# A change to a kernel

A Trainium2 kernel in raw Bass. Each change is traced through the code before it is run; then its result is given, and at the end why.

## The inputs

From the reference program:

~~~python
kernel_name = 'mk_perceiver_d2_seqx_r4_9c1bb4'
~~~

The reference program's inputs, by name, type and shape:

~~~text
x: float32 [1, 256, 512]
ctx_2048: float32 [1, 4096, 512]
mask_BxS2_bk0: bool [1, 4096]
L0_attn_wq: float32 [512, 512]
L0_attn_wk: float32 [512, 512]
L0_attn_wv: float32 [512, 512]
L0_attn_wo: float32 [512, 512]
L0_ffn_gate_w: float32 [32, 512]
L0_ffn_w11: float32 [32, 256, 512]
L0_ffn_w33: float32 [32, 256, 512]
L0_ffn_w22: float32 [32, 512, 256]
L0_ffn_sw1: float32 [512, 512]
L0_ffn_sw2: float32 [512, 512]
L0_ffn_sw3: float32 [512, 512]
L1_attn_Wq: float32 [2048, 512]
L1_attn_bq: float32 [2048]
L1_attn_Wk: float32 [512, 512]
L1_attn_bk: float32 [512]
L1_attn_Wv: float32 [512, 512]
L1_attn_bv: float32 [512]
L1_attn_Wo: float32 [512, 2048]
L1_attn_bo: float32 [512]
L1_attn_key_weights: float32 [32]
L1_ffn_gate_w: float32 [512, 8]
L1_ffn_w_gate: float32 [8, 512, 352]
L1_ffn_w_up: float32 [8, 512, 352]
L1_ffn_w_down: float32 [8, 352, 512]
L1_ffn_sw_gate: float32 [512, 704]
L1_ffn_sw_up: float32 [512, 704]
L1_ffn_sw_down: float32 [704, 512]
~~~

## The kernel

This version passes the check below. Parts that the changes do not touch are left out, as marked.

~~~python
from contextlib import ExitStack
import concourse.bass as bass
from concourse import mybir
F32 = mybir.dt.float32
BF16 = mybir.dt.bfloat16
F32R = mybir.dt.float32r
ALU = mybir.AluOpType
ACT = mybir.ActivationFunctionType
AX = mybir.AxisListType
P = 128
T = 256
TA = T // P
D = 512
DC = D // P
S2 = 4096
EPS = 1e-5
HIGHEST = 3.4e38
SR = 6
WU = 2 * DC * P + D
XH = 16
XC = T // XH
XS = S2 * D // T
XT = XS // P
XHA = P // XC
XSCALE = 0.25
KR = 3 * XC + 2
# ... lines 27 to 41 stand in the diff
FIRST_BUSY = 18
class Count:
    def __init__(self, sem):
        self.sem, self.n = sem, 0
    def inc(self, ins, by=1):
        ins.then_inc(self.sem, by)
        self.n += by
        return self.n
def size(dt):
    return 2 if dt == BF16 else 1 if dt == mybir.dt.uint8 else 4
class Area:
    def __init__(self, nc, lo, hi):
        self.nc, self.base, self.hi = nc, lo, hi
    def at(self, kib, name, shape, dt=F32):
        n = size(dt)
        for d in shape[1:]:
            n *= d
        assert self.base + kib * 1024 + n <= self.hi, (name, kib, n)
        self.end = kib + n / 1024
        return self.nc.alloc_sbuf_tensor_at(name, shape, dt, offset=self.base + int(kib * 1024))
class Shared:
    pass
class Gates:
    pass
def setup(nc, ctx):
    g = Shared()
    g.nc = nc
    def sb(name, shape, dt=F32):
        return ctx.enter_context(nc.sbuf_tensor(name, shape, dt))
    def sem(name):
        return ctx.enter_context(nc.semaphore(name))
    g.sem = sem
    g.bank = ctx.enter_context(nc.psum_tensor("bank", [P, 8, 512], F32))
    g.ident = sb("ident", [P, P])
    g.identb = sb("identb", [P, P], BF16)
    g.X = sb("X", [P, TA, D])
    g.xn = sb("xn", [P, TA, D])
    g.xnT = sb("xnT", [P, DC, T])
    g.stats = sb("stats", [P, TA, 6])
    g.mv = sb("mv", [P, TA, 2])
    g.rstd = sb("rstd", [P, TA, 1])
    g.var = sb("var", [P, TA, 1])
    g.std = sb("std", [P, TA, 1])
    g.small = sb("head_sums", [P, 8, 2])
    g.rden = sb("head_rden", [P, 4, 2])
    g.warm = sb("warm", [P, 1])
    g.arena_size = 184 * 1024
    slab = ctx.enter_context(nc.sbuf_tensor("slab", [P, g.arena_size // 4], F32))
    g.slab = slab
    base = nc.sbuf_base - g.arena_size
    g.area = Area(nc, base, base + g.arena_size)
    g.ident_ready = sem("ident_ready")
    g.dve_step = Count(sem("dve_step"))
    g.var_ready = sem("var_ready")
    g.std_ready = sem("std_ready")
    g.xn_ready = sem("xn_ready")
    g.xn_turned = sem("xn_turned")
    g.xnT_ready = sem("xnT_ready")
    g.stage = 0
    return g
def norm_dve(g, dve, k, link):
    nc = g.nc
    for a in range(TA):
        ins = nc.vector.bn_stats(g.stats[:, a, :], g.X[:, a, :])
    link(ins)
    for a in range(TA):
        ins = nc.vector.bn_aggr(g.mv[:, a, :], g.stats[:, a, :])
    link(ins)
    nc.vector.tensor_scalar(g.var[:, :, :], g.mv[:, :, 1:2], EPS, None, ALU.add).then_inc(g.var_ready, 1)
    dve.wait_ge(g.std_ready, k + 1)
    link(nc.vector.reciprocal(g.rstd[:, :, :], g.std[:, :, :]))
    if k == 0:
        for a in range(TA):
            ins = nc.vector.tensor_scalar(g.std[:, a, :], g.rstd[:, a, :], g.rstd[:, a, :], None, ALU.mult)
        link(ins)
        for a in range(TA):
            ins = nc.vector.tensor_scalar(g.std[:, a, :], g.std[:, a, :], -0.5, g.var[:, a, :], ALU.mult, ALU.mult)
        link(ins)
        for a in range(TA):
            ins = nc.vector.tensor_scalar(g.rstd[:, a, :], g.std[:, a, :], 1.5, g.rstd[:, a, :], ALU.add, ALU.mult)
        link(ins)
    else:
        link(nc.vector.tensor_tensor(g.std[:, :, :], g.rstd[:, :, :], g.rstd[:, :, :], ALU.mult))
        link(nc.vector.scalar_tensor_tensor(out=g.std[:, :, :], in0=g.std[:, :, :], scalar=-0.5, in1=g.var[:, :, :],
                                            op0=ALU.mult, op1=ALU.mult))
        link(nc.vector.scalar_tensor_tensor(out=g.rstd[:, :, :], in0=g.std[:, :, :], scalar=1.5, in1=g.rstd[:, :, :],
                                            op0=ALU.add, op1=ALU.mult))
    for a in range(TA):
        nc.vector.tensor_scalar(g.xn[:, a, :], g.X[:, a, :], g.mv[:, a, 0:1], g.rstd[:, a, :],
                                ALU.subtract, ALU.mult).then_inc(g.xn_ready, 1)
def norm_act(g, act, k):
    act.wait_ge(g.ident_ready, 2)
    g.nc.scalar.activation(g.warm[:, :], g.ident[:, 0:1], ACT.Sqrt)
    act.wait_ge(g.var_ready, k + 1)
    g.nc.scalar.activation(g.std[:, :, :], g.var[:, :, :], ACT.Sqrt).then_inc(g.std_ready, 1)
def norm_turn_act(g, act, k):
    for a in range(TA):
        act.wait_ge(g.xn_turned, TA * (k - 1) + a + 1)
        g.nc.scalar.copy(g.xnT[:, :, a * P:a * P + P],
                         g.bank[:, 6 + a, :].rearrange("p (d t) -> p d t", d=DC)).then_inc(g.xnT_ready, 1)
def keep_busy(g, times, b):
    wide = g.identb[:, :].unsqueeze(1).to_broadcast([P, 4, P])
    for i in range(times):
        g.nc.tensor.matmul(g.bank[:, b, :], g.identb[:, :], wide, start=True, stop=True)
def norm_turn_pe(g, pe, k):
    keep_busy(g, 8, 5)
    for a in range(TA):
        pe.wait_ge(g.xn_ready, TA * k + a + 1)
        for d in range(DC):
            ins = g.nc.tensor.transpose(g.bank[:, 6 + a, d * P:d * P + P], g.xn[:, a, d * P:d * P + P], g.ident[:, :])
        ins.then_inc(g.xn_turned, 1)
    keep_busy(g, 5, 5)
def cross_attention_0(g, x, ctx_rows, ctx_vt, first_loads):
    nc, sem, bank, ident, X, xn = g.nc, g.sem, g.bank, g.ident, g.X, g.xn
    dve_step = g.dve_step
    at = g.area.at
    kst = at(32, "kst", [P, 2, XK], F32R)
    qst = at(64, "qst", [P, XH, D], F32R)
    probs = at(96, "probs", [P, PR, 512])
    vraw = at(120, "vraw", [P, 2, XT, XC])
    vext = at(128, "vext", [P, 2, XT, 2 * XC])
    kraw = at(144, "kraw", [P, 2, 1024])
    ksplit = at(152, "ksplit", [P, 2, 1024], F32R)
    qsplit = at(160, "qsplit", [P, 2, TA, D], F32R)
    nd = [at(32, "nd0", [P, 4, 2, D]), at(144, "nd1", [P, 4, 2, D])]
    osb = at(168, "osb", [P, 2, D])
    pm = at(172, "pm", [P, 2, 4, 8])
    negmax = at(172.25, "negmax", [P, 2, 4])
# ... lines 170 to 177 stand in the diff
    kraw_loaded = [sem("kraw_loaded0"), sem("kraw_loaded1")]
    vraw_loaded = [sem("vraw_loaded0"), sem("vraw_loaded1")]
    split_step = sem("split_step")
    split_stored = sem("split_stored")
    first_high_stored = sem("first_high_stored")
    stack_lo = [sem("stack_lo0"), sem("stack_lo1")]
    stack_hi = [sem("stack_hi0"), sem("stack_hi1")]
    const_set = sem("const_set")
    v_ready = sem("v_ready")
    qsplit_ready = sem("qsplit_ready")
    pre_scores = sem("pre_scores")
    pre_reduced = sem("pre_reduced")
    negmax_ready = sem("negmax_ready")
    nsplit_step = sem("nsplit_step")
    negmax_turned = sem("negmax_turned")
    negmax_stacked = sem("negmax_stacked")
    scores = sem("scores")
    probs_ready = sem("probs_ready")
    pv_done = sem("pv_done")
    o_copied = sem("o_copied")
    o_stored = [sem("o_stored0"), sem("o_stored1")]
    nd_loaded = [sem("nd_loaded0"), sem("nd_loaded1")]
# ... lines 200 to 211 stand in the diff
        @block.sync
        def _(sp):
            def load_raw(h):
                sp.dma_start(kraw[:, h % 2, :], ctx_rows[h]).then_inc(kraw_loaded[h % 2], 16)
            def load_v(h):
                sp.dma_start(vraw[:, h % 2], ctx_vt[h]).then_inc(vraw_loaded[h % 2], 16)
            def load_nd(h):
                r = XC * (h % XHA)
                sp.dma_start(nd[h // XHA][r:r + XC].rearrange("c g k t -> c (g k) t"),
                             oscratch[h].rearrange("(q c) t -> c q t", c=XC)).then_inc(nd_loaded[h // XHA], 16)
            def store_split(h):
                sp.wait_ge(split_step, 2 * h + 2)
                sp.dma_start(kscratch[h].rearrange("k p n -> p k n"), ksplit[:, :, :].bitcast(F32)).then_inc(split_stored, 16)
            def load_rows(h, half, rows):
                row, part = rows
                keys = kscratch[h, part].rearrange("(c s) n -> c (s n)", c=XC)
                for j in range(2):
                    lo = half * XK // 2
                    sp.dma_start(kst[64 * j + row:64 * j + row + XC, h % 2, lo:lo + XK // 2].bitcast(F32),
                                 keys[:, j * XK + lo:j * XK + lo + XK // 2]).then_inc([stack_lo, stack_hi][half][h % 2], 16)
            def load_stack(h, half):
                if half == 0:
                    sp.wait_ge(split_stored, 16 * h + 16)
                if h >= 2:
                    sp.wait_ge(scores, XT * (h - 2) + XT // 2 * (half + 1))
                for rows in K_ROWS:
                    load_rows(h, half, rows)
            def load_q(h):
                for row, part in Q_ROWS:
# ... lines 241 to 248 stand in the diff
            sp.wait_ge(split_step, 2)
            sp.dma_start(kscratch[0, 1], ksplit[:, 1, :].bitcast(F32)).then_inc(split_stored, 16)
            sp.wait_ge(first_high_stored, 16)
            load_rows(0, 0, K_ROWS[0])
            load_rows(0, 0, K_ROWS[2])
            sp.wait_ge(split_stored, 16)
            load_rows(0, 0, K_ROWS[1])
            sp.wait_ge(stack_lo[0], 192)
            load_stack(0, 1)
            sp.wait_ge(qsplit_ready, 4)
            for h in range(XH):
                if h < XH - 1:
# ... lines 261 to 275 stand in the diff
                if h < XH - 2:
                    sp.wait_ge(split_step, 2 * h + 2)
                    load_raw(h + 2)
                    sp.wait_ge(v_ready, h + 1)
                    load_v(h + 2)
                if 3 <= h < 7:
                    first_loads(sp, h - 3)
            sp.wait_ge(o_stored[0], 16 * XH // 2)
            sp.wait_ge(nd_set, 2)
            load_nd(XH - 2)
            sp.wait_ge(scores, XT * (XH - 1))
            for h in range(XHA):
                load_nd(h)
        @block.gpsimd
        def _(pool):
            for j in range(2):
                nc.gpsimd.memset(qst[64 * j + 32:64 * j + 34, 0, :].bitcast(F32), 0.0).then_inc(const_set, 1)
            pool.wait_ge(const_set, 2)
            nc.gpsimd.memset(ident[:, :], 0.0).then_inc(g.ident_ready, 1)
            pool.wait_ge(g.ident_ready, 1)
            nc.gpsimd.affine_select(out=ident[:, :], in_=ident[:, :], compare_op=ALU.not_equal, fill=1.0, base=0,
                                    pattern=[[-1, P]], channel_multiplier=1).then_inc(g.ident_ready, 1)
            pool.wait_ge(g.ident_ready, 2)
            for j in range(2):
                nc.gpsimd.memset(kst[64 * j + 32:64 * j + 34, 0, 0:XK // 2].bitcast(F32), 1.0).then_inc(const_set, 1)
            pool.wait_ge(const_set, 4)
            def split(h):
                pool.wait_ge(kraw_loaded[h % 2], h // 2 * 16 + 16)
                if h > 0:
                    pool.wait_ge(split_stored, 16 * h)
                    if h == 1:
                        pool.wait_ge(first_high_stored, 16)
                    nc.gpsimd.tensor_copy(ksplit[:, 0, :], kraw[:, h % 2, :]).then_inc(split_step, 1)
                pool.wait_ge(split_step, 2 * h + 1)
                nc.gpsimd.tensor_tensor(ksplit[:, 1, :], kraw[:, h % 2, :], ksplit[:, 0, :].bitcast(F32),
                                        ALU.subtract).then_inc(split_step, 1)
            def values(h):
                pool.wait_ge(vraw_loaded[h % 2], h // 2 * 16 + 16)
                if h >= 2:
                    pool.wait_ge(pv_done, XG * (h - 1))
                nc.gpsimd.tensor_copy(vext[:, h % 2, :, 0:XC], vraw[:, h % 2]).then_inc(v_ready, 1)
            split(0)
            pool.wait_ge(qsplit_ready, 4)
            pool.wait_ge(split_step, 2)
            for j in range(2):
                nc.gpsimd.memset(kst[64 * j + 32:64 * j + 34, 0, XK // 2:XK].bitcast(F32), 1.0).then_inc(const_set, 1)
            pool.wait_ge(const_set, 6)
            split(1)
            pool.wait_ge(split_step, 4)
            for j in range(2):
                nc.gpsimd.memset(kst[64 * j + 32:64 * j + 34, 1, :].bitcast(F32), 1.0).then_inc(const_set, 1)
# ... lines 327 to 336 stand in the diff
            values(0)
# ... lines 338 to 349 stand in the diff
                if h < XH - 2:
                    split(h + 2)
        @block.vector
        def _(dve):
            def link(ins):
                dve.wait_ge(dve_step.sem, dve_step.inc(ins))
            dve.wait_ge(x_loaded, 16)
            norm_dve(g, dve, 0, link)
            for a in range(TA):
                dve.wait_ge(g.xn_ready, a + 1)
# ... lines 360 to 378 stand in the diff
            rows = ident[:, :].rearrange("p (e c) -> p c e", e=4)
            nc.vector.memset(select[:, 0, 0:XC], 0.0)
            nc.vector.tensor_reduce(select[:, 0, XC:], rows[:, 0:XC, :], AX.X, ALU.add)
            for n in range(2):
                ins = nc.vector.tensor_reduce(select[:, 1, n * XC:n * XC + XC], rows[:, XC:, :], AX.X, ALU.add)
            ins.then_inc(nd_set, 1)
            for a in (1, 0):
                dve.wait_ge(nd_loaded[a], 16 * (XHA - a))
                for q in range(1, 4):
                    link(nc.vector.tensor_tensor(nd[a][:, 0], nd[a][:, 0], nd[a][:, q], ALU.add))
                link(nc.vector.reciprocal(nd[a][:, 1, 1, :], nd[a][:, 0, 1, :]))
                link(nc.vector.tensor_tensor(nd[a][:, 0, 0, :], nd[a][:, 0, 0, :], nd[a][:, 1, 1, :], ALU.mult))
                link(nc.vector.tensor_tensor(X[:, a, :], X[:, a, :], nd[a][:, 0, 0, :], ALU.add))
            dve.wait_ge(last_summed, 1)
            link(nc.vector.reciprocal(last_rden[96:P, :], bank[96:P, 0, :]))
            dve.wait_ge(last_summed, 2)
            link(nc.vector.tensor_tensor(last_num[96:P, :], bank[96:P, 1, :], last_rden[96:P, :], ALU.mult))
            nc.vector.tensor_tensor(X[96:P, 1, :], X[96:P, 1, :], last_num[96:P, :], ALU.add).then_inc(x_final, 1)
            dve.wait_ge(x_final, 1)
        @block.scalar
        def _(act):
            def copy_o(h):
                act.wait_ge(pv_done, XG * (h + 1))
# ... lines 402 to 410 stand in the diff
            nc.scalar.copy(ksplit[:, 0, :], kraw[:, 0, :]).then_inc(split_step, 1)
            act.wait_ge(g.var_ready, 1)
            nc.scalar.activation(g.std[:, :, :], g.var[:, :, :], ACT.Sqrt).then_inc(g.std_ready, 1)
            for row, part in Q_ROWS:
                act.wait_ge(qsplit_ready, part + 1)
# ... lines 416 to 426 stand in the diff
                    nc.scalar.activation(probs[:, (XT * h + n) % PR, :], bank[:, bank_of(h, n), :], ACT.Exp,
                                         scale=XSCALE).then_inc(probs_ready, 1)
                    if n == 4 and h > 0:
                        copy_o(h - 1)
# ... lines 431 to 444 stand in the diff
                    if r == 0:
                        pe.wait_ge(stack_lo[h % 2], 192 * (h // 2 + 1))
                        pe.wait_ge(const_set, 4 if h == 0 else 10)
                    if r == 16:
                        pe.wait_ge(stack_hi[h % 2], 96 * (h // 2 + 1))
                        pe.wait_ge(const_set, 6)
                    if h > 0 or r >= 2:
                        pe.wait_ge(pre_reduced, XP * h + r - 1)
                ins = nc.tensor.matmul(bank[:, 2 * (r % 2) + j, :], qst[64 * j:64 * j + KR, h, tt * P:tt * P + P],
                                       kst[64 * j:64 * j + KR, h % 2, c * 512:c * 512 + 512], start=True, stop=True)
# ... lines 455 to 470 stand in the diff
                cols = slice(D // 2 * half, D // 2 * half + D // 2)
                if half == 0:
                    pe.wait_ge(probs_ready, XT * h + 4 * q + 4)
                    if q == 0:
                        pe.wait_ge(v_ready, h + 1)
                        if h > 0:
                            pe.wait_ge(o_copied, h)
                for e in range(4):
                    n = 4 * q + e
                    ins = nc.tensor.matmul(bank[32 * e:32 * e + 32, 6, cols], vext[:, h % 2, chunk(n), :], probs[:, (XT * h + n) % PR, cols],
                                           start=q == 0 and half == 0, stop=q == XG - 1 and half == 1)
                if half == 1:
                    ins.then_inc(pv_done, 1)
            def pv_group(h, q):
                pe.wait_ge(probs_ready, XT * h + 4 * q + 4)
                if q == 0:
                    pe.wait_ge(v_ready, h + 1)
                    pe.wait_ge(o_copied, h)
                for e in range(4):
                    n = 4 * q + e
                    ins = nc.tensor.matmul(bank[32 * e:32 * e + 32, 6, :], vext[:, h % 2, chunk(n), :], probs[:, (XT * h + n) % PR, :],
                                           start=q == 0, stop=q == XG - 1)
                ins.then_inc(pv_done, 1)
            def late_score(h, n):
                s = n - 2 * LAGP
                if s >= 0:
                    score(h, s)
                elif h > 0:
                    score(h - 1, XT + s)
            def late_values(h, i):
                q, half = divmod(i - LAGP - 1 - PVLAG, 2)
                if q >= 0:
                    pv(h, q, half)
                elif h > 0:
                    pv(h - 1, XG + q, half)
            def keep_busy(times):
                for i in range(times):
                    for j in range(2):
                        nc.tensor.matmul(bank[:, 2 + j, :], qst[64 * j:64 * j + KR, XH - 2, 0:P],
                                         kst[64 * j:64 * j + KR, (XH - 1) % 2, 0:512], start=True, stop=True)
# ... lines 511 to 517 stand in the diff
                    pre(0, r, j)
# ... lines 519 to 543 stand in the diff
                    keep_busy(1)
                late_values(last, i)
            for q in range(XG + VLAG):
                if q < XG:
                    for e in range(4):
                        score(last, 4 * q + e)
                    keep_busy(2 - q % 2)
                if q == 0:
                    late_values(last, LAGP)
                elif q == 1:
                    late_values(last, LAGP + 1)
                    late_values(last, LAGP + 2)
                if q >= VLAG:
                    pv_group(last, q - VLAG)
            pe.wait_ge(nd_set, 3)
            pe.wait_ge(o_copied, XH)
            for n in (1, 0):
                nc.tensor.matmul(bank[96:P, 1 - n, :], select[:, n, :], osb[:, 1, :], start=True, stop=True).then_inc(last_summed, 1)
def self_attention(g, k, name, heads, dk, q_tiles, kv_tile_of, v_col_of, pairs, w, wo_high, wo_rest, table, kw, bias, area_at,
                   turned_sb, late, job_banks, turn_banks, fills, wo_slot, wo_early, w_loaded, tables_loaded, wo_loaded, first_loads, later_loads, ahead):
    nc, sem, bank, X = g.nc, g.sem, g.bank, g.X
    per = P // dk
    NQ = q_tiles * P
    NP = heads // 2
    jobs = [("k", 0, a) for a in range(TA)] + [("v", 0, a) for a in range(TA)]
    jobs += [("q", c, a) for c in range(NQ // 512) for a in range(TA)]
    J = len(jobs)
    EARLY = J - late
    at = lambda kib, what, shape: area_at(kib, f"{name}_{what}", shape)
    qtok = at(0, "qtok", [P, TA, NQ])
    kib = TA * NQ * 4 / 1024
    ktok = at(kib, "ktok", [P, TA, 512])
    vtok = at(kib + 4, "vtok", [P, TA, 512])
    rot = at(kib + 8, "rot", [P, 3, 2, 512])
    qT = at(kib + 20, "qT", [P, q_tiles, T])
    kT = at(2 * kib + 20, "kT", [P, 4, T])
    soft = at(2 * kib + 24, "soft", [P, SR, 3 * P])
    aohi = area_at(0, f"{name}_aohi", [P, q_tiles, T], F32R)
    aolo = area_at(kib + 20, f"{name}_aolo", [P, q_tiles, T], F32R)
    nmax = g.small[:, 0:4]
    denom = g.small[:, 4:8]
    rden = g.rden
    proj_done = sem(name + "_proj_done")
    rot_step = Count(sem(name + "_rot_step"))
    rotated = sem(name + "_rotated")
    v_copied = sem(name + "_v_copied")
    turned = sem(name + "_turned")
    turn_copied = sem(name + "_turn_copied")
    s_ready = sem(name + "_s_ready")
    maxed = sem(name + "_maxed")
    exp_done = sem(name + "_exp_done")
    inverted = sem(name + "_inverted")
    normed = sem(name + "_normed")
    p_turned = sem(name + "_p_turned")
    pt_copied = sem(name + "_pt_copied")
    pv_done = sem(name + "_pv_done")
    ao_hi = sem(name + "_ao_hi")
    ao_lo = sem(name + "_ao_lo")
    wo_hi = sem(name + "_wo_hi")
    wo_lo = sem(name + "_wo_lo")
    out_done = sem(name + "_out_done")
    rot_jobs = [j for j, (kind, c, a) in enumerate(jobs) if kind != "v"]
    v_jobs = [j for j, (kind, c, a) in enumerate(jobs) if kind == "v"]
    RJ = len(rot_jobs)
    RE = RJ - late - (1 if late else 0)
    TE = RE - (1 if late else 0)
    first_ahead, pieces = ahead[4:]
    def ends_tile(m):
        return 0 <= m < NP and (2 * m + 2) % per == 0
    def wo_tile_at(i):
        return i * q_tiles // NP if i < NP and i * q_tiles % NP == 0 else None
    with nc.Block() as block:
        @block.sync
        def _(sp):
            first_loads(sp)
            if later_loads:
                sp.wait_ge(proj_done, J)
                later_loads(sp)
        @block.tensor
        def _(pe):
# ... lines 624 to 642 left out
            def turn(r):
                kind, c, a = jobs[rot_jobs[r]]
                pe.wait_ge(rotated, r + 1)
                if r >= 2:
                    pe.wait_ge(turn_copied, r - 1)
                src = (ktok if kind == "k" else qtok)[:, a, 512 * c:512 * c + 512]
                for f in range(4):
                    ins = nc.tensor.transpose(bank[:, turn_banks[r], f * P:f * P + P], src[:, f * P:f * P + P], g.ident[:, :])
                ins.then_inc(turned, 1)
# ... lines 652 to 664 left out
            def turn_probs(n, fill):
# ... lines 666 to 669 left out
                for f in range(3):
                    ins = nc.tensor.transpose(bank[:, 2 + n % 2, f * P:f * P + P], soft[:, n % SR, f * P:f * P + P], g.ident[:, :])
# ... lines 672 to 700 left out
            for j in range(EARLY):
                may_project(j)
                project(j, range(DC))
                while r < RJ and rot_jobs[r] <= j - 2:
                    turn(r)
                    r += 1
            if not late:
                for r in range(r, RJ):
                    turn(r)
                    keep_busy(g, 6, 7)
            pe.wait_ge(v_copied, TA)
            for i in range(NP + 5):
                if late and 0 <= i - 1 < RJ - TE:
                    turn(TE + i - 1)
# ... lines 715 to 719 left out
                elif i < 3:
# ... lines 721 to 732 left out
        def _(dve):
            def link(ins):
                dve.wait_ge(g.dve_step.sem, g.dve_step.inc(ins))
            norm_dve(g, dve, k, link)
            def rotate(r):
# ... lines 738 to 746 left out
                cos = tab[:, a, 0, :].unsqueeze(1).to_broadcast([P, 512 // dk, dk])
# ... lines 748 to 754 left out
                for t in range(2):
                    s1 = sin[:, :, t].unsqueeze(1).to_broadcast([P, 512 // dk, dk // 2])
# ... lines 757 to 759 left out
                if kind == "q" and kw is not None:
                    n = rot_step.inc(nc.vector.tensor_tensor(rot[:, 0, r % 2, :], rot[:, 0, r % 2, :], rot[:, 1, r % 2, :], ALU.add))
                    dve.wait_ge(rot_step.sem, n)
                    f = kw[:, 512 // dk * c:512 // dk * (c + 1)].unsqueeze(2).to_broadcast([P, 512 // dk, dk])
# ... lines 764 to 827 left out
            if bias is not None:
                for a in range(TA):
                    link(nc.vector.tensor_tensor(X[:, a, :], X[:, a, :], bias["o"], ALU.add))
            for a in range(TA):
                dve.wait_ge(out_done, a + 1)
                link(nc.vector.tensor_tensor(X[:, a, :], X[:, a, :], bank[:, 6 + a, :], ALU.add))
        @block.scalar
        def _(act):
            norm_act(g, act, k)
            norm_turn_act(g, act, k)
            def copy_turn(r):
# ... lines 839 to 841 left out
                nc.scalar.copy(dst[:, 4 * c:4 * c + 4, a * P:a * P + P],
# ... lines 843 to 850 left out
            def copy_turned(n):
# ... lines 852 to 854 left out
                nc.scalar.copy(turned_sb[n % 4][:, :], bank[:, 2 + n % 2, 0:3 * P]).then_inc(pt_copied, 1)
            def high_ao(m):
                q = 2 * m // per
                act.wait_ge(pv_done, 2 * m + 2)
                nc.scalar.copy(aohi[:, q, :], bank[:, 4 + q % 2, 0:T]).then_inc(ao_hi, 1)
            def high_ahead(piece):
# ... lines 861 to 864 left out
                ins = nc.scalar.copy(rings.hi[k][j][:, cols], raw[k][:, j, cols])
                if half == 1:
                    ins.then_inc(rings.w_hi, 1)
            def high_wo(q):
# ... lines 869 to 873 left out
                nc.scalar.copy(wo_high[:, wo_slot(q), :], w["o"][:, q, :]).then_inc(wo_hi, 1)
# ... lines 875 to 906 left out
def experts(g, k, name, E, width, choose, gate_w, gate_loaded, raw, raw_loaded, wall, cb, parts_at, rings, AHEAD, DONE,
            first_loads, later_loads, out=None):
    nc, sem, bank, X = g.nc, g.sem, g.bank, g.X
# ... lines 910 to 912 left out
    at = lambda kib, what, shape, dt=F32: g.area.at(kib, f"{name}_{what}", shape, dt)
# ... lines 914 to 970 left out
    def place(s, j):
        return (U * s + j) % 4
# ... lines 973 to 977 left out
    def cut_high(act, n, s, j):
# ... lines 979 to 982 left out
        nc.scalar.copy(hi[s % R][j][:, :], raw[s % 2][:, j, :]).then_inc(w_hi, 1)
# ... lines 984 to 987 left out
    with nc.Block() as block:
# ... lines 989 to 996 left out
        def _(sp):
# ... lines 998 to 1006 left out
            if out is not None:
                out_stored = sem("out_stored")
                for a in range(TA):
                    sp.wait_ge(x_summed, a + 1)
                    sp.dma_start(out[a * P:a * P + P], X[:, a, :]).then_inc(out_stored, 16)
                sp.wait_ge(out_stored, 16 * TA)
        @block.tensor
        def _(pe):
# ... lines 1015 to 1024 left out
            def down(n, s, j, last=False):
                u, r = n * U + j, rows[j]
                b = place(s, j)
                dn = 2 * DC * P
                pe.wait_ge(act_ready, u + 1)
                for a in range(TA):
                    for p, (l, w) in enumerate(((ahi, hi[s % R][j]), (alo, hi[s % R][j]), (ahi, lo[s % R][j]))):
                        ins = nc.tensor.matmul(bank[:, 4 + a, :], l[0:r, b, a * P:a * P + P], w[0:r, dn:dn + D],
                                               start=isinstance(n, int) and n == 0 and j == 0 and p == 0, stop=last and p == 2,
                                               skip_group_check=True)
                ins.then_inc(down_done, 1)
            def step(n, s, j):
                b, u, r = place(s, j), n * U + j, rows[j]
# ... lines 1038 to 1047 left out
                if isinstance(n, int) and u == AHEAD - 2:
                    pe.wait_ge(c_ready, 1)
                    for a in range(TA):
                        ins = nc.tensor.transpose(bank[0:E, 7, a * P:a * P + P], gates.c[:, a, :], g.ident[:, :])
# ... lines 1052 to 1054 left out
                elif not (isinstance(n, int) and n == 0):
# ... lines 1056 to 1058 left out
            down(N - 1, (N - 1) % 4, U - 1, last=True)
        @block.scalar
        def _(act):
# ... lines 1062 to 1068 left out
            nc.scalar.copy(xhi[:, :, :], g.xnT[:, :, :]).then_inc(x_hi, 1)
# ... lines 1070 to 1078 left out
            def step(n, s, j):
                b, u, r = place(s, j), n * U + j, rows[j]
# ... lines 1081 to 1087 left out
                nc.scalar.copy(ahi[0:r, b, :], acts[0:r, b % 2, :]).then_inc(act_hi, 1)
# ... lines 1089 to 1092 left out
        def _(dve):
            def link(ins):
                dve.wait_ge(g.dve_step.sem, g.dve_step.inc(ins))
# ... lines 1096 to 1103 left out
            def gate():
                dve.wait_ge(z_ready, 1)
                if choose == "softmax":
                    link(nc.vector.tensor_copy(G.z[:, :, :], bank[:, 6, 0:TA * E].rearrange("p (a e) -> p a e", a=TA)))
                    link(nc.vector.tensor_reduce(G.one[:, :, :], G.z[:, :, :], AX.X, ALU.max))
                    nc.vector.tensor_tensor(G.t[:, :, :], G.z[:, :, :], G.one[:, :, :].to_broadcast([P, TA, E]),
                                            ALU.subtract).then_inc(gate_in, 1)
                    dve.wait_ge(gate_exp, 1)
                    link(nc.vector.tensor_reduce(G.one[:, :, :], G.s[:, :, :], AX.X, ALU.add))
                    link(nc.vector.reciprocal(G.one[:, :, :], G.one[:, :, :]))
                    link(nc.vector.tensor_tensor(G.s[:, :, :], G.s[:, :, :], G.one[:, :, :].to_broadcast([P, TA, E]), ALU.mult))
# ... lines 1115 to 1119 left out
                def keep_top(out, val, n, top):
# ... lines 1121 to 1123 left out
                    least = G.m8[:, :, top - 1:top].to_broadcast([P, TA, n])
                    nc.vector.tensor_tensor(gt, val[:, :, :], least, ALU.is_gt)
                    link(nc.vector.tensor_tensor(eq, val[:, :, :], least, ALU.is_equal))
                    link(nc.vector.tensor_reduce(G.one[:, :, :], gt, AX.X, ALU.add))
                    for a in range(TA):
                        link(nc.vector.tensor_tensor_scan(G.pre[:, a, 0:n], g.ones[:, 0:n], G.eq[:, a, 0:n], 0.0, ALU.mult, ALU.add))
                    link(nc.vector.tensor_tensor(pre, pre, G.one[:, :, :].to_broadcast([P, TA, n]), ALU.add))
# ... lines 1131 to 1136 left out
                else:
                    link(nc.vector.tensor_reduce(G.g8[:, :, :], G.z[:, :, :].rearrange("p a (g e) -> p a g e", g=8), AX.X, ALU.max))
# ... lines 1139 to 1141 left out
                    for op, row in ((ALU.mult, G.m), (ALU.add, G.g8)):
                        for a in range(TA):
                            link(nc.vector.tensor_tensor(z4[:, a], z4[:, a], row[:, a, :].unsqueeze(2).to_broadcast([P, 8, 4]), op))
                    keep_top(G.r[:, :, :], G.z, E, 6)
                    link(nc.vector.tensor_tensor(G.c[:, :, :], G.s[:, :, :], G.r[:, :, :], ALU.mult))
                    link(nc.vector.tensor_reduce(G.one[:, :, :], G.c[:, :, :], AX.X, ALU.add))
                    link(nc.vector.reciprocal(G.one[:, :, :], G.one[:, :, :]))
                    link(nc.vector.tensor_tensor(G.c[:, :, :], G.c[:, :, :], G.one[:, :, :].to_broadcast([P, TA, E]), ALU.mult))
# ... lines 1150 to 1153 left out
            def step(n, s, j):
                b, u, r = place(s, j), n * U + j, rows[j]
# ... lines 1156 to 1177 left out
            for a in range(TA):
                nc.vector.tensor_tensor(X[:, a, :], X[:, a, :], bank[:, 4 + a, :], ALU.add).then_inc(x_summed, 1)
            dve.wait_ge(x_summed, TA)
def cross_attention_1(g, k, ctxT, ctxT_loaded, ctx_chunks, mask, first_loads, later_loads):
    nc, sem, bank, X = g.nc, g.sem, g.bank, g.X
    at = g.area.at
# ... lines 1184 to 1224 left out
    with nc.Block() as block:
# ... lines 1226 to 1237 left out
        def _(pe):
# ... lines 1239 to 1251 left out
            def turn(i):
                pe.wait_ge(exp_done, TA * (i * MP // MI) + TA)
                if i >= 2:
                    pe.wait_ge(p_lo, i - 1)
                for t in range(2):
                    for a in range(TA):
                        ins = nc.tensor.transpose(bank[:, 4 + i % 2, t * T + a * P:t * T + a * P + P],
                                                  pr[:, a, (2 * i + t) * P:(2 * i + t + 1) * P], g.ident[:, :])
                ins.then_inc(p_turned, 1)
# ... lines 1261 to 1273 left out
            for i in range(MI + 1):
                if i < MI:
                    turn(i)
# ... lines 1277 to 1279 left out
        def _(dve):
            def link(ins):
                dve.wait_ge(g.dve_step.sem, g.dve_step.inc(ins))
# ... lines 1283 to 1297 left out
            for c in range(MC):
# ... lines 1299 to 1303 left out
                if c == 3:
                    link(nc.vector.tensor_reduce(okay[:, :], mb[:, :], AX.X, ALU.max))
# ... lines 1306 to 1309 left out
            link(nc.vector.tensor_reduce(nmx[:, :], pmx[:, :, :], AX.X, ALU.max))
            nc.vector.tensor_scalar(nmx[:, :], nmx[:, :], -SC, None, ALU.mult).then_inc(maxed, 1)
            for i in range(MI):
# ... lines 1313 to 1317 left out
                elif i % 2 and 3 <= i < MI - 1:
                    cut_rest(MC + (i + 1) // 2)
            link(nc.vector.tensor_reduce(den[:, :], sums[:, :, :], AX.X, ALU.add))
# ... lines 1321 to 1323 left out
            for a in range(TA):
                link(nc.vector.scalar_tensor_tensor(out=X[:, a, :], in0=bank[:, 6 + a, :], scalar=den[:, a:a + 1],
                                                    in1=X[:, a, :], op0=ALU.mult, op1=ALU.add))
        @block.scalar
        def _(act):
            def cut_high(c):
# ... lines 1330 to 1333 left out
                elif c >= MC + 2:
                    act.wait_ge(pv_done, 2 * (c - MC - 1))
                nc.scalar.copy(whi[c % 2][:, :, :], x[:, :, :]).then_inc(w_hi, 1)
# ... lines 1337 to 1343 left out
            for a in range(TA):
                act.wait_ge(g.xn_turned, TA * (k - 1) + a + 1)
                nc.scalar.copy(xhi[:, :, a * P:a * P + P],
# ... lines 1347 to 1351 left out
            for i in range(MI):
# ... lines 1353 to 1355 left out
                nc.scalar.copy(phi[:, i % 4].rearrange("p t n -> p (t n)"), bank[:, 4 + i % 2, :]).then_inc(p_hi, 1)
# ... lines 1357 to 1359 left out
                elif i % 2:
# ... lines 1361 to 1372 left out
        sem, at = g.sem, g.area.at
# ... lines 1374 to 1454 left out
def kernel(**inputs):
# ... lines 1456 to 1494 left out
    arrays = {
        "x": v["x"].reshape(T, D),
        "ctx_rows": ctx.reshape(XH, P, 1024),
        "ctx_vt": c(ctx.reshape(XH, XC, XT, P).transpose(0, 3, 2, 1)),
# ... lines 1499 to 1522 left out
    ins = {n: nc.dram_tensor(n, a.shape, mybir.dt.from_np(a.dtype), kind="ExternalInput").ap() for n, a in arrays.items()}
# ... lines 1524 to 1527 left out
~~~

## The check

Each version is built for the chip and then run in the instruction-level simulator with its race detector on. The run must end, and the outputs must be finite and agree with the reference within bounds. A version can fail by a data race, a semaphore race, a deadlock, NaN or inf, wrong values, a read of memory that it has not written, or a refusal by the build. The simulator fills memory that was never written with NaN and refuses most reads of bytes that still belong to an earlier tile. The race detector takes semaphore waits and drains, with what follows from them, as order. Queue order serves between TensorE's matmuls and transposes, except in the row-tile case below; on another engine it does not order a compute instruction's write after an earlier compute instruction's read, whatever the distance. It also counts as data races, when nothing orders them, two engines on one PSUM bank and 32-partition quadrant, reads included; two matmuls from different row tiles of one tiling mode into one bank and quadrant; and two Pool instructions in which different Q7 cores both read or both write the same 16 partitions, the cores being counted from each operand's start partition. A wait on an engine's compute instruction covers its earlier compute instructions. Most reads of SBUF or PSUM bytes last written under another tensor's name are refused, padding included.

## Change 1, to the kernel above

~~~diff
--- before.py
+++ after.py
@@ -27,15 +27,12 @@
 XK = XS // 2
 XP = XT // 2
 XG = XT // 4
-XSLOTS = XT + 1
 PR = 12
 K_ROWS = [(0, 0), (XC, 1), (2 * XC + 2, 0)]
 Q_ROWS = [(0, 0), (XC, 0), (2 * XC + 2, 1)]
-NSW = 98
 LAGP = 7
 PVLAG = 2
-TURN_UNIT = 4
-TURN_AT = 2 * (XP + TURN_UNIT - LAGP)
+FIRST_V = LAGP + 1 + PVLAG
 S_BANKS = [4, 5, 7]
 LAST_BANKS = [0, 1, 4, 5, 7]
 VLAG = 2
@@ -170,8 +167,8 @@
     select = at(174.625, "select", [P, 2, 2 * XC])
     last_num = at(176, "last_num", [P, D])
     last_rden = at(178, "last_rden", [P, D])
-    identr = at(172.5, "identr", [P, P], F32R)
-    nsplit = at(173, "nsplit", [P, 4, NSW], F32R)
+    nsplit = at(172.5, "nsplit", [P, 2, 32], F32R)
+    nturned = at(173, "nturned", [32, 2, P], F32R)
     kscratch = nc.dram_tensor("kscratch", [XH, 2, P, 1024], F32, kind="Internal").ap()
     oscratch = nc.dram_tensor("oscratch", [XH, P, D], F32, kind="Internal").ap()
     x_loaded = sem("x_loaded")
@@ -200,12 +197,10 @@
     nd_set = sem("nd_set")
     last_summed = sem("last_summed")
     x_final = sem("x_final")
-    def place(n):
-        return n if n < TURN_AT else n + 1
-    def s_bank(h, slot):
-        return S_BANKS[(XSLOTS * h + slot) % 3]
+    def s_bank(h, n):
+        return S_BANKS[(XT * h + n) % 3]
     def bank_of(h, n):
-        return LAST_BANKS[n % len(LAST_BANKS)] if h == XH - 1 else s_bank(h, place(n))
+        return LAST_BANKS[n % len(LAST_BANKS)] if h == XH - 1 else s_bank(h, n)
     def chunk(n):
         return n % 2 * (XT // 2) + n // 2
     with nc.Block() as block:
@@ -241,8 +236,10 @@
                     for j in range(2):
                         sp.dma_start(qst[64 * j + row:64 * j + row + XC, h, :].bitcast(F32),
                                      qsplit[XC * (h % XHA):XC * (h % XHA) + XC, part, h // XHA, :].bitcast(F32)).then_inc(stack_lo[h % 2], 16)
-            sp.dma_start(X[:, :, :], x.rearrange("(a p) d -> p a d", p=P)).then_inc(x_loaded, 16)
-            load_raw(0)
+            def stack_negmax(h):
+                sp.wait_ge(negmax_turned, h + 1)
+                for j in range(2):
+                    sp.dma_start(qst[64 * j + 32:64 * j + 34, h, :].bitcast(F32), nturned[0:8, h % 2, :].bitcast(F32)).then_inc(negmax_stacked, 16)
             load_raw(1)
             sp.wait_ge(split_step, 1)
             sp.dma_start(kscratch[0, 0], ksplit[:, 0, :].bitcast(F32)).then_inc(first_high_stored, 16)
@@ -261,15 +258,19 @@
                     store_split(h + 1)
                     load_stack(h + 1, 0)
                     load_q(h + 1)
+                    if h > 0:
+                        stack_negmax(h)
                     load_stack(h + 1, 1)
                 if h == 0:
                     load_v(0)
                     load_v(1)
+                    stack_negmax(0)
                 if h == XH - 1:
                     sp.wait_ge(o_stored[0], 16 * (XH // 2 - 1))
                     sp.wait_ge(o_stored[1], 16 * (XH // 2 - 1))
                     for n in range(XHA, XH - 2):
                         load_nd(n)
+                    stack_negmax(h)
                 if h > 0:
                     sp.wait_ge(o_copied, h)
                     sp.dma_start(oscratch[h - 1], osb[:, (h - 1) % 2, :]).then_inc(o_stored[(h - 1) % 2], 16)
@@ -327,10 +328,8 @@
             for j in range(2):
                 nc.gpsimd.memset(qst[64 * j + 32:64 * j + 34, 1:XH, :].bitcast(F32), 0.0).then_inc(const_set, 1)
             pool.wait_ge(const_set, 10)
-            nc.gpsimd.tensor_copy(identr[:, :], ident[:, :]).then_inc(g.ident_ready, 1)
+            nc.gpsimd.tensor_copy(g.identb[:, :], ident[:, :]).then_inc(g.ident_ready, 1)
             pool.wait_ge(g.ident_ready, 3)
-            nc.gpsimd.tensor_copy(g.identb[:, :], ident[:, :]).then_inc(g.ident_ready, 1)
-            pool.wait_ge(g.ident_ready, 4)
             nc.gpsimd.memset(nsplit[:, :, :].bitcast(F32), 0.0).then_inc(const_set, 1)
             nc.gpsimd.memset(vext[:, :, :, XC:], 1.0).then_inc(const_set, 1)
             pool.wait_ge(const_set, 12)
@@ -338,12 +337,11 @@
             pool.wait_ge(v_ready, 1)
             for h in range(XH):
                 pool.wait_ge(negmax_ready, h + 1)
-                if h > 0:
-                    pool.wait_ge(negmax_turned, h)
-                both = negmax[:, h % 2, :].unsqueeze(2).to_broadcast([P, 4, 2])
-                nc.gpsimd.tensor_copy(nsplit[:, :, 32:97:64], both).then_inc(nsplit_step, 1)
+                if h >= 2:
+                    pool.wait_ge(negmax_turned, h - 1)
+                nc.gpsimd.tensor_copy(nsplit[:, h % 2, 0:4], negmax[:, h % 2, :]).then_inc(nsplit_step, 1)
                 pool.wait_ge(nsplit_step, 2 * h + 1)
-                nc.gpsimd.tensor_tensor(nsplit[:, :, 33:98:64], both, nsplit[:, :, 32:97:64].bitcast(F32),
+                nc.gpsimd.tensor_tensor(nsplit[:, h % 2, 4:8], negmax[:, h % 2, :], nsplit[:, h % 2, 0:4].bitcast(F32),
                                         ALU.subtract).then_inc(nsplit_step, 1)
                 if h < XH - 1:
                     values(h + 1)
@@ -360,19 +358,23 @@
                 nc.vector.tensor_copy(qsplit[:, 0, a], xn[:, a, :]).then_inc(qsplit_ready, 1)
                 dve.wait_ge(qsplit_ready, 2 * a + 1)
                 nc.vector.tensor_tensor(qsplit[:, 1, a], xn[:, a, :], qsplit[:, 0, a].bitcast(F32), ALU.subtract).then_inc(qsplit_ready, 1)
-            def stack_negmax(h):
-                dve.wait_ge(negmax_turned, h + 1)
-                nc.vector.tensor_copy(qst[96:98, h, :], bank[96:98, s_bank(h - 1, TURN_AT), :]).then_inc(negmax_stacked, 1)
+            def turn_negmax(h):
+                dve.wait_ge(nsplit_step, 2 * h + 2)
+                if h >= 2:
+                    dve.wait_ge(negmax_stacked, 32 * (h - 1))
+                for q in range(4):
+                    ins = nc.vector.tensor_copy(nturned[:, h % 2, 32 * q:32 * q + 32], nsplit[32 * q:32 * q + 32, h % 2, :])
+                ins.then_inc(negmax_turned, 1)
             for h in range(XH):
                 for r in range(XP):
-                    if h >= 1 and r == TURN_UNIT:
-                        stack_negmax(h - 1)
+                    if h >= 1 and r == 1:
+                        turn_negmax(h - 1)
                     dve.wait_ge(pre_scores, XP * h + r + 1)
                     nc.vector.tensor_reduce(pm[:, h % 2, r % 4, r // 4:r // 4 + 1], bank[:, 2 * (r % 2):2 * (r % 2) + 2, :],
                                             AX.XY, ALU.max).then_inc(pre_reduced, 1)
                 dve.wait_ge(pre_reduced, XP * (h + 1))
                 nc.vector.tensor_reduce(negmax[:, h % 2, :], pm[:, h % 2], AX.X, ALU.max, negate=True).then_inc(negmax_ready, 1)
-            stack_negmax(XH - 1)
+            turn_negmax(XH - 1)
             dve.wait_ge(split_stored, 16 * XH)
             nc.vector.memset(nd[1][96:P, :, 0, :], 0.0).then_inc(nd_set, 1)
             nc.vector.memset(nd[1][96:P, :, 1, :], 1.0).then_inc(nd_set, 1)
@@ -402,9 +404,6 @@
                 if h >= 2:
                     act.wait_ge(o_stored[h % 2], h // 2 * 16)
                 nc.scalar.copy(osb[:, h % 2, :], bank[:, 6, :]).then_inc(o_copied, 1)
-            def stack_negmax(h):
-                act.wait_ge(negmax_turned, h + 1)
-                nc.scalar.copy(qst[32:34, h, :], bank[32:34, s_bank(h - 1, TURN_AT), :]).then_inc(negmax_stacked, 1)
             act.wait_ge(g.ident_ready, 2)
             nc.scalar.activation(g.warm[:, :], ident[:, 0:1], ACT.Sqrt)
             act.wait_ge(kraw_loaded[0], 16)
@@ -416,11 +415,8 @@
                 for j in range(2):
                     nc.scalar.dma_start(qst[64 * j + row:64 * j + row + XC, 0, :].bitcast(F32),
                                         qsplit[0:XC, part, 0, :].bitcast(F32)).then_inc(stack_lo[0], 16)
-            stack_negmax(0)
             for h in range(XH):
                 for n in range(XT):
-                    if n == TURN_AT and h < XH - 1:
-                        stack_negmax(h + 1)
                     act.wait_ge(scores, XT * h + n + 1)
                     if n % 4 == 0 and not (h == 0 and n < PR):
                         act.wait_ge(pv_done, XG * h + n // 4 + 1 - PR // 4)
@@ -431,14 +427,6 @@
             copy_o(XH - 1)
         @block.tensor
         def _(pe):
-            def turn(h):
-                pe.wait_ge(nsplit_step, 2 * h + 2)
-                if h > 0:
-                    pe.wait_ge(probs_ready, XT * (h - 1) + TURN_AT - 2)
-                for tt in range(4):
-                    ins = nc.tensor.matmul(bank[0:NSW, s_bank(h - 1, TURN_AT), tt * P:tt * P + P], nsplit[:, tt, :], identr[:, :],
-                                           start=True, stop=True)
-                ins.then_inc(negmax_turned, 1)
             def pre(h, r, j):
                 c, tt = r // 4, r % 4
                 if j == 1:
@@ -455,16 +443,14 @@
                 if j == 0:
                     ins.then_inc(pre_scores, 1)
             def score(h, n):
-                m, j, slot = n // 2, n % 2, place(n)
+                m, j = n // 2, n % 2
                 if n == 0:
-                    pe.wait_ge(negmax_stacked, 2 * h + 2)
+                    pe.wait_ge(negmax_stacked, 32 * (h + 1))
                 if h == XH - 1:
                     if n >= 2:
                         pe.wait_ge(probs_ready, XT * h + n + 1 - len(LAST_BANKS))
-                elif slot == TURN_AT + 3:
-                    pe.wait_ge(negmax_stacked, 2 * h + 4)
-                elif h > 0 or slot >= 3:
-                    pe.wait_ge(probs_ready, XT * h + (slot if slot < TURN_AT + 3 else slot - 1) - 2)
+                elif h > 0 or n >= 3:
+                    pe.wait_ge(probs_ready, XT * h + n - 2)
                 nc.tensor.matmul(bank[:, bank_of(h, n), :], kst[64 * j:64 * j + KR, h % 2, m * P:m * P + P],
                                  qst[64 * j:64 * j + KR, h, :], start=True, stop=True).then_inc(scores, 1)
             def pv(h, q, half):
@@ -511,7 +497,7 @@
             def first_busy(times, h):
                 for i in range(times):
                     for j in range(2):
-                        nc.tensor.matmul(bank[:, 4 + j, :], qst[64 * j:64 * j + KR, h, 0:P], kst[64 * j:64 * j + KR, h, 0:512],
+                        nc.tensor.matmul(bank[:, 4 + j, :], kst[64 * j:64 * j + KR, h, 0:P], kst[64 * j:64 * j + KR, h, 0:512],
                                          start=True, stop=True)
             for r in range(XP):
                 for j in (1, 0):
@@ -519,25 +505,23 @@
                 if r >= FIRST_BUSY:
                     first_busy(3, 0)
             pe.wait_ge(const_set, 12)
-            pe.wait_ge(g.ident_ready, 3)
             for h in range(XH - 1):
                 for i in range(XP):
-                    if i == TURN_UNIT:
-                        turn(h)
                     for e in range(2):
                         late_score(h, 2 * i + e)
                         pre(h + 1, i, 1 - e)
+                        if e == 0 and i == FIRST_V + 1:
+                            late_values(h, FIRST_V)
                     if h == 0 and i < LAGP:
                         first_busy(3, 1)
                     elif h == 0 and i < LAGP + 1 + PVLAG:
                         for n in range(2):
                             nc.tensor.matmul(bank[:, 6, :], qst[0:KR, 1, 0:P], kst[0:KR, 1, 0:512], start=True, stop=True)
-                    late_values(h, i)
+                    if i != FIRST_V:
+                        late_values(h, i)
             last = XH - 1
             pe.wait_ge(pre_reduced, XP * XH)
             for i in range(LAGP):
-                if i == TURN_UNIT:
-                    turn(last)
                 for e in range(2):
                     late_score(last, 2 * i + e)
                 if i % 2 == 0:
~~~

### Trace

1. Hunks in order.
 - Constants: `XSLOTS`, `NSW`, `TURN_UNIT`, `TURN_AT` go; `FIRST_V = LAGP + 1 + PVLAG` = 10 comes in.
 - Buffers: `identr` and the old `nsplit` go; `nsplit` [P,2,32] at 172.5 and `nturned` [32,2,P] at 173 come in.
 - Banks: `place` goes; `s_bank` uses `XT * h + n`.
 - Sync: `stack_negmax(h)` is added; the lines `sp.dma_start(X[:, :, :], ...)` and `load_raw(0)` carry minus signs. Further down, three calls of `stack_negmax` are added.
 - Pool: the `identr` copy goes, and the `nsplit` writes take slot `h % 2`.
 - Vector: `turn_negmax` replaces `stack_negmax`.
 - Scalar: `stack_negmax` and its two call sites go.
 - Tensor: `turn` goes, the waits in `score` change, the stationary operand of `first_busy` becomes `kst`, and `late_values(h, 10)` moves into unit 11.

2. Sizes: XH=16, XC=16, XS=8192, XT=64, XK=4096, XP=32, XG=16, XHA=8, KR=50. The new `nsplit` takes 2·32·4 = 256 B, 172.5 to 172.75 KiB. `nturned` takes 2·128·4 = 1024 B, 173 to 174 KiB. `pm` ends at 172.25, `negmax` 32 B later, and `select` starts at 174.625. No overlap.

3. Score banks: for h=0, n=0,1,2 give banks 4,5,7, and n=3 gives 4 again, with the wait `probs_ready >= 1`. A middle trip, h=1, n=0, is sequence 64, bank 5; its predecessor on that bank is sequence 61, and the wait is `XT * h + n - 2` = 62, so exps 0 to 61 are done. The last score of h=14, n=63, waits for 14·64+61 = 957 and follows sequence 956 on its bank. The count is right.

4. Removed waits on Tensor: does PE still need `g.ident_ready` at 3? It guarded `identr` for `turn`, which is gone. `identb` is used only by the global `keep_busy` in later blocks; the local `keep_busy` reads `qst` and `kst`. Nothing in this block reads `identb`.

5. `first_busy(3, 0)` now reads only `kst` rows. At r >= 18, `pre` has already waited on `stack_lo[0]`, `stack_hi[0]` and `const_set`, so columns 0 to 511 of slot 0 are written. `first_busy(3, 1)` stands after the `pre(1, 0, j)` calls, which wait on `stack_lo[1] >= 192` and `const_set >= 10`.

6. Pool to Vector: for h=0 the two Pool writes raise `nsplit_step` to 2, and `turn_negmax(0)` waits for `2 * h + 2` = 2. For h=2 Pool rewrites slot 0 after `negmax_turned >= 1`, so the earlier reads are finished. `nturned` slot 0 is rewritten at h=2 after `negmax_stacked >= 32`, both DMAs of h=0. At the last trip, h=15, PE waits for 32·16 = 512, which equals 16 calls of two DMAs. These counts agree.

7. What does `turn_negmax` compute? `nc.vector.tensor_copy(nturned[:, h % 2, 32 * q:32 * q + 32], nsplit[32 * q:32 * q + 32, h % 2, :])` is a copy, giving nturned[p, 32q+f] = nsplit[32q+p, f]. `stack_negmax` then takes rows 0 to 7 as if row tt held 128 tokens of tile tt. That layout needs a 32x32 transposition. The Trainium skill's VectorE page lists transposition as its own 32×32 block path, distinct from a copy. Rows 0 to 7 therefore carry tokens 32q+0 to 32q+7 only, with zeros in columns 8 to 31 of each group. The shift in the scores is wrong. A softmax shift cancels if exp stays in range, so the effect on the output is not determined by the code alone. This is a possible value or inf fault.

8. The DMA in `stack_negmax` writes [2, 512] from [8, 128]. Both hold 1024 elements in the same flat order. Whether the builder insists on equal shapes is not stated; the Trainium skill does not say.

9. `late_values(h, 10)` gives `divmod(0, 2)`, so q=0, half=0, the first value matmul of head h. It is emitted at unit 11 after the first `late_score`/`pre` pair, before `late_values(h, 11)`, half=1. The `if i != FIRST_V` line keeps it from running twice. Its wait for `o_copied >= h` depends on Scalar's `copy_o(h-1)` at n=4, which needs scores of head h up to 5; with `s = n - 14` these come at units 7 to 9. No cycle here.

10. Sync order around the new waits: at h=0 `stack_negmax(0)` follows `load_stack(1, 1)`, `load_v(0)` and `load_v(1)`. Pool's h=0 `nsplit` work comes after `values(0)`, whose `vraw` load is already issued. For h=1, `stack_negmax(1)` needs `turn_negmax(1)` at head 2's r=1, whose `pre(2, ...)` needs `stack_lo[0]` at 384, queued before it by `load_stack(2, 0)` and `load_q(2)`. Unit r=1 needs only the low half of the stack. No cycle.

11. Now the two removed loads. Who writes `X` and raises `x_loaded`? Vector begins with `dve.wait_ge(x_loaded, 16)`. The only increment of `x_loaded` in this function was `.then_inc(x_loaded, 16)` on the removed DMA. The diff adds no DMA with `x_loaded`. The semaphore is local, made by `x_loaded = sem("x_loaded")`, and `first_loads(sp, h - 3)` is not given it. So it stays 0.

12. Who raises `kraw_loaded[0]`? `load_raw(h)` increments `kraw_loaded[h % 2]`. The remaining early call is `load_raw(1)`, which raises `kraw_loaded[1]`. The next even call is `load_raw(2)`, inside the `for h` loop. Before it, Sync waits on `sp.wait_ge(split_step, 1)`. For head 0 that first increment is Scalar's `nc.scalar.copy(ksplit[:, 0, :], kraw[:, 0, :]).then_inc(split_step, 1)`, behind `act.wait_ge(kraw_loaded[0], 16)`. Pool's `split(0)` waits on the same semaphore and then on `split_step`.

13. The chain: Scalar waits for `kraw_loaded[0]`, which Sync can raise only after `split_step` reaches 1, which only Scalar can give. Separately, Vector waits for `x_loaded` for ever, so `qsplit_ready` stays 0. PE blocks in `pre(0, 0, 1)`, since the `kst` stack is never loaded. Every engine stops near the start, on every schedule.

14. Weighing. The missing loads are certain and come before any score, so the copy in step 7 is never reached. The run is expected to stop with all engines waiting. The remaining doubt is a build refusal over the [8,128] to [2,512] DMA, which no printed line establishes. The forecast is a hang.

Verdict before the run: it deadlocks (chance of passing: 3 in 100).

### Result

The version deadlocked.

~~~text
DeadlockException: Deadlock detected!
simulate(): machine quiescent with 19 timeline(s) still parked — deadlock:
  core 0 I-120: parked on SemWait { wait: SyncWait { sync_type: semaphore, id: 133, ant_name: Some("split_step"), wait_mode: sem_ge_imm, wait_value: Some(1), wait_reg: None }, receive_overhead_ns: 0 }
  core 0 I-2111: parked on SemWait { wait: SyncWait { sync_type: semaphore, id: 129, ant_name: Some("kraw_loaded0"), wait_mode: sem_ge_imm, wait_value: Some(16), wait_reg: None }, receive_overhead_ns: 8 }
  core 0 I-4473: parked on SemWait { wait: SyncWait { sync_type: semaphore, id: 136, ant_name: Some("stack_lo0"), wait_mode: sem_ge_imm, wait_value: Some(192), wait_reg: None }, receive_overhead_ns: 12 }
  core 0 I-664: parked on SemWait { wait: SyncWait { sync_type: semaphore, id: 129, ant_name: Some("kraw_loaded0"), wait_mode: sem_ge_imm, wait_value: Some(16), wait_reg: None }, receive_overhead_ns: 8 }
  core 0 I-886: parked on SemWait { wait: SyncWait { sync_type: semaphore, id: 128, ant_name: Some("x_loaded"), wait_mode: sem_ge_imm, wait_value: Some(16), wait_reg: None }, receive_overhead_ns: 7 }
[cut]
~~~

## Trying a fix

Steps 11 to 13 found it: `x_loaded` and `kraw_loaded0` are parked at 16, `split_step` at 1 and `stack_lo0` at 192. The removed X load and `load_raw(0)` must come back ahead of `load_raw(1)`, before Sync's first wait.

~~~diff
--- before.py
+++ after.py
@@ -241,4 +241,6 @@
                 for j in range(2):
                     sp.dma_start(qst[64 * j + 32:64 * j + 34, h, :].bitcast(F32), nturned[0:8, h % 2, :].bitcast(F32)).then_inc(negmax_stacked, 16)
+            sp.dma_start(X[:, :, :], x.rearrange("(a p) d -> p a d", p=P)).then_inc(x_loaded, 16)
+            load_raw(0)
             load_raw(1)
             sp.wait_ge(split_step, 1)
~~~

Both loads are issued before any wait, so Vector and Scalar can start and raise the counts the others need. The build already accepted the DMA from [8, 128] to [2, 512], since the simulation ran. The copy in `turn_negmax` remains: its shift is constant over the keys of a query and cancels after the softmax while exp stays in range, which moderate scores times 0.25 make likely. Wrong values from it are the main remaining risk. Chance of passing: 80 in 100.

The patched version passed the check.

The run confirms that the two restored lines cure the hang; it was not run on a chip. Every new part of the change stays, and no order is added beyond that of the kernel before it. The pass does not make the shift right: `turn_negmax` still copies where the layout needs a 32×32 transposition, another place to mend. It shows only that the outputs stay within bounds with the wrong shift.

## Why change 1 failed

The rule, from the code: a semaphore wait ends only if enough increments can reach it without depending on the wait itself. Before the change, Sync issued the load of `X` and `load_raw(0)` ahead of every wait in its queue, so both semaphores had producers that depended on nothing. Either deletion alone would hang the kernel.

A chip would hang too: the waits can never be met there either, and the Trainium skill's page on hangs names unsatisfiable semaphore waits as a usual cause.

The trace in hindsight. Steps 11 to 13 decided it, and they hold: one semaphore without a producer, and one whose next producer stands inside a circle of waits.

Step 7 was right to leave the effect of the plain copy open. The patched version keeps that copy and passes, so the wrong shift did not take these inputs out of bounds. The shift is the same for all keys of a query, so it cancels as long as exp stays in range. What is lost is the protection that subtracting the true maximum gives, and other inputs could need it.

The doubt of steps 8 and 14, the [8, 128] to [2, 512] DMA, is settled for the builder: the failing version was built and simulated with that line, and the patched version passes with it. No deciding step rested on left-out lines; what step 4 says of `identb` in later blocks is not fully printed, but only this block matters there.

To carry over. When a change deletes a `then_inc`, check that each wait on its semaphore can still get enough increments from producers that do not depend on that wait; a later load on the same semaphore does not help if it stands behind that wait's own consequences.
